# A change to a kernel

A Trainium2 kernel in Tile. Each change is traced through the code before it is run; then its result is given, and at the end why.

## The kernel

This version passes the check below. Lines that stand in the diff are not repeated here, as marked.

~~~python
from collections import deque
from contextlib import ExitStack
import concourse.bass as bass
import concourse.tile as tile
from concourse import bass_isa, mybir
from concourse._compat import with_exitstack
from concourse.masks import make_identity
F32 = mybir.dt.float32
I32 = mybir.dt.int32
U8 = mybir.dt.uint8
AF = mybir.ActivationFunctionType
ALU = mybir.AluOpType
AX = mybir.AxisListType
PSUM = bass.MemoryType.PSUM
DRAM = bass.MemoryType.DRAM
# ... lines 16 to 21 stand in the diff
LN_EPS = 1e-5
COS_EPS = 1e-4
TINY = 1e-37
MAGIC = 1597463007.0
@with_exitstack
def gnn_stack(ctx: ExitStack, tc: tile.TileContext, a: dict, N: int, out: bass.AP):
    nc = tc.nc
    NT = (N + P - 1) // P
    NP = NT * P
    NB = (NP + CH - 1) // CH
    LASTP = N - (NT - 1) * P
    assert LASTP == P - 1
    def bw(b):
        return min(CH, NP - b * CH)
    def tiles_of(b):
        return range(4 * b, min(4 * b + 4, NT))
    const = ctx.enter_context(tc.tile_pool(name="const", bufs=1))
    big = ctx.enter_context(tc.tile_pool(name="big", bufs=1))
    wts = ctx.enter_context(tc.tile_pool(name="wts", bufs=1))
    cols = ctx.enter_context(tc.tile_pool(name="cols", bufs=2))
    mpool = ctx.enter_context(tc.tile_pool(name="mpool", bufs=2))
    work = ctx.enter_context(tc.tile_pool(name="work", bufs=2))
    dram = ctx.enter_context(tc.tile_pool(name="dram", bufs=1, space=DRAM))
    ps_o = ctx.enter_context(tc.tile_pool(name="ps_o", bufs=5, space=PSUM))
    ps_b = ctx.enter_context(tc.tile_pool(name="ps_b", bufs=3, space=PSUM))
    def bank(name):
        return ps_b.tile([P, CH], F32, tag="pb", name=name)
    ident = const.tile([P, P], F32, name="ident")
    make_identity(nc, ident)
    ones = const.tile([P, P], F32, name="ones")
    nc.vector.memset(ones, 1.0)
    ispad = ident[:, P - 1 : P]
    notpad = const.tile([P, 1], F32, name="notpad")
    nc.vector.tensor_scalar(
        notpad, ispad, -1.0, 1.0, ALU.mult, ALU.add
    )
    V = [
        [big.tile([P, D + 1], F32, name=f"v{i}_{t}") for t in range(NT)]
        for i in range(2)
# ... lines 61 to 67 stand in the diff
        return t
    def load_w(name, pool=wts, tag=None):
        src = a[name].rearrange("(h p) n -> p h n", p=P)
        return load("w_" + name, [P, 2, a[name].shape[1]], src, pool, tag)
    w = {}
    def rsqrt(dst, v, n):
        g = cols.tile([P, n], I32, tag="rs_g", name="rs_g")
        nc.vector.tensor_scalar(g, v.bitcast(I32), -0.5, MAGIC, ALU.mult, ALU.add)
        y = g.bitcast(F32)
        vh = cols.tile([P, n], F32, tag="rs_v", name="rs_v")
        nc.vector.tensor_scalar(vh, v, -0.5, None, ALU.mult)
        for k in range(3):
            q = cols.tile([P, n], F32, tag="rs_q", name="rs_q")
            nc.vector.tensor_tensor(q, y, y, ALU.mult)
            nc.vector.tensor_tensor(q, q, vh, ALU.mult)
            z = dst if k == 2 else cols.tile([P, n], F32, tag="rs_y", name="rs_y")
# ... lines 84 to 90 stand in the diff
                nc.tensor.matmul(
                    pr[:, s * D : (s + 1) * D],
                    ac[:, h, s : s + 1].to_broadcast([P, P]),
                    wt[:, h, :],
                    start=(h == 0),
                    stop=(h == 1),
                )
# ... lines 98 to 106 stand in the diff
        wk = load_w("l2_wk", wts, "scratch2")
        bq = load("bq", [P, 2], a["l2_bq"])
        w["v"] = load_w("l2_wvt")
# ... lines 110 to 115 stand in the diff
                nc.tensor.matmul(
                    pg[:, f * D : (f + 1) * D],
                    wq[:, h, f * P : (f + 1) * P],
                    wk[:, h, :],
                    start=(h == 0),
                    stop=(h == 1),
# ... lines 122 to 127 stand in the diff
                nc.tensor.matmul(
                    pu[:, f : f + 1],
                    wk[:, h, f * P : (f + 1) * P],
                    bq[:, h : h + 1],
                    start=(h == 0),
                    stop=(h == 1),
                )
        u = wts.tile([P, 2], F32, tag="u", name="u")
        nc.scalar.copy(u, pu[:, :2])
        w["G"], w["u"] = G, u
# ... lines 138 to 143 stand in the diff
                nc.tensor.matmul(
                    pw[:, f * D : (f + 1) * D],
                    w0t[:, h, f * P : (f + 1) * P],
                    w1[:, h, :],
                    start=(h == 0),
                    stop=(h == 1),
# ... lines 150 to 155 stand in the diff
                nc.tensor.matmul(
                    pw[:, f * D : (f + 1) * D],
                    w1[:, h, f * P : (f + 1) * P],
                    w0t[:, h, :],
                    start=(h == 0),
                    stop=(h == 1),
# ... lines 162 to 173 stand in the diff
        xT = work.tile([P, 2, CH], F32, tag="x4k", name="xT", bufs=2)
        nc.sync.dma_start(
            xT[:, :, :wd],
            a["xT"].rearrange("(h p) n -> p h n", p=P)[:, :, g * CH : g * CH + wd],
        )
        xTs[g] = xT
    def load_x(g):
        for t in tiles_of(g):
            nc.sync.dma_start(V[0][t][:, :D], a["x"][t * P : (t + 1) * P, :])
    def prep0(g):
        wd = bw(g)
        xT = xTs[g]
        ts_ = tiles_of(g)
        ss = cols.tile([P, 2, 4], F32, tag="ss", name="ss")
        if len(ts_) < 4:
            nc.vector.memset(ss, 1.0)
        qks = []
        for k, t in enumerate(ts_):
            pm = bank("pqk")
            for h in range(2):
                nc.tensor.matmul(
                    pm[:, : 2 * H],
                    xT[:, h, k * P : (k + 1) * P],
                    w["qk"][:, h, :],
# ... lines 198 to 232 stand in the diff
    masks = {}
    def new_mask(b):
        return mpool.tile([P, NT * CH], U8, tag="mask", name="mask")
    def mask(b, j, n=1):
        wd = bw(b)
        return masks[b][:, j * wd : (j + n) * wd]
    def fetch_mask(b):
        m = new_mask(b)
        nc.sync.dma_start(m[:, : NT * bw(b)], mask_d[b])
# ... lines 242 to 248 stand in the diff
        nc.sync.dma_start(st[:, : 2 * wd], src[:, j * wd : (j + 2) * wd])
        stages[b, j] = st
    def take_adj(b, j):
        wd = bw(b)
        st = stages.pop((b, j))[:, : 2 * wd]
        nc.vector.tensor_scalar(mask(b, j, 2), st, 0, None, ALU.is_gt)
        if j == 0:
            adj_sum[b] = work.tile([P, 2 * CH], I32, tag="acc", name="acc", bufs=1)
            nc.scalar.copy(adj_sum[b][:, : 2 * wd], st)
        else:
            acc = adj_sum[b][:, : 2 * wd]
            nc.vector.tensor_tensor(acc, acc, st, ALU.add)
    anyadj = {}
# ... lines 262 to 268 stand in the diff
        n = len(tiles_of(b))
        pa = bank("pasum")
        for k in range(n):
            nc.tensor.matmul(
                pa[:, k : k + 1],
                af[:, k * P : (k + 1) * P],
                ones[:, :1],
                start=True,
                stop=True,
            )
        am = cols.tile([P, 4], F32, tag="am0", name="am0")
        nc.vector.tensor_scalar(am[:, :n], pa[:, :n], 0.0, 0.5, ALU.is_gt, ALU.mult)
# ... lines 281 to 287 stand in the diff
        return e
    def weights0(b, j):
# ... lines 290 to 297 stand in the diff
            FT[j // 4][:, 0, (j % 4) * P : (j % 4 + 1) * P],
            FT[b][:, 1, :wd],
            start=True,
            stop=True,
        )
        t_ = work.tile([P, CH], F32, tag="a", name="ex", bufs=3)
        nc.scalar.activation(t_[:, :wd], ps[:, :wd], AF.Exp)
        return masked(b, j, t_)
    gq = {}
    def block2(b):
        wd = bw(b)
        g = work.tile([P, 2, CH], F32, tag="x4k", name="gT", bufs=2)
        for o in range(2):
            pm = bank("pgq")
            for h in range(2):
                nc.tensor.matmul(
                    pm[:, :wd],
                    w["G"][:, h, o * P : (o + 1) * P],
                    FT[b][:, h, :wd],
                    start=(h == 0),
                    stop=(h == 1),
                )
            nc.scalar.activation(
                g[:, o, :wd], pm[:, :wd], AF.Identity, bias=w["u"][:, o : o + 1]
            )
            yield
        gm = cols.tile([P, 2], F32, tag="gm", name="gm")
        nc.vector.tensor_reduce(
            gm, g[:, :, :wd], AX.X, ALU.max, apply_absolute_value=True
        )
        nc.vector.tensor_tensor(gm, gm, gm, ALU.mult)
        g1 = cols.tile([P, 1], F32, tag="g1", name="g1")
        nc.vector.tensor_tensor(g1, gm[:, 0:1], gm[:, 1:2], ALU.add)
        yield
        pn = bank("pn")
        nc.tensor.matmul(pn[:, :1], ones, g1, start=True, stop=True)
        yield
        n2 = cols.tile([P, 1], F32, tag="n2", name="n2")
        nc.vector.tensor_scalar(n2, pn[:, :1], TINY, None, ALU.max)
        off = cols.tile([P, 1], F32, tag="off", name="off")
        rsqrt(off, n2, 1)
        nc.vector.tensor_tensor(off, off, n2, ALU.mult)
        nc.vector.tensor_scalar(off, off, -1.0, 80.0, ALU.mult, ALU.add)
        nc.vector.tensor_scalar(off, off, 0.0, None, ALU.min)
        gq[b] = g, off
    def weights2(b, j):
        wd = bw(b)
        g, off = gq[b]
        ps = bank("ps")
        for h in range(2):
            nc.tensor.matmul(
                ps[:, :wd],
                FT[j // 4][:, h, (j % 4) * P : (j % 4 + 1) * P],
                g[:, h, :wd],
                start=(h == 0),
                stop=(h == 1),
            )
        t_ = work.tile([P, CH], F32, tag="a", name="ex", bufs=3)
        nc.scalar.activation(
            t_[:, :wd], ps[:, :wd], AF.Exp, bias=off, scale=1.0 / D**0.5
        )
        return masked(b, j, t_)
    class Gat:
        def __init__(self, key):
            self.row = w["row_" + key]
            self.sd = cols.tile([P, 2, NT], F32, tag="sd", name="sd")
            self.th = cols.tile([P, NT], F32, tag="th", name="th")
            self.rh = cols.tile([P, NT], F32, tag="rh", name="rh")
            self.nrh = cols.tile([P, NT], F32, tag="nrh", name="nrh")
            self.u = {}
        def scores(self, t, x):
            for i in range(2):
                jk = work.tile([P, D], F32, tag="ejunk", name="ejunk", bufs=2)
                nc.vector.tensor_tensor_reduce(
                    jk,
                    x,
                    self.row[:, i, :],
                    1.0,
                    0.0,
                    ALU.mult,
                    ALU.add,
                    self.sd[:, i, t : t + 1],
                )
        def shift(self, n):
            mx = cols.tile([P, 2], F32, tag="mx", name="mx")
            nc.vector.tensor_reduce(mx, self.sd[:, :, :n], AX.X, ALU.max)
            am = cols.tile([P, 2], F32, tag="am", name="am")
            nc.gpsimd.partition_all_reduce(am, mx, P, bass_isa.ReduceOp.max)
            self.nd = cols.tile([P, 1], F32, tag="nd", name="nd")
            self.nc = cols.tile([P, 1], F32, tag="ncs", name="ncs")
            self.ub = cols.tile([P, 1], F32, tag="ub", name="ub")
            nc.vector.tensor_scalar(self.nd, am[:, 1:2], -BETA, None, ALU.mult)
            nc.vector.tensor_tensor(self.nc, am[:, 0:1], am[:, 1:2], ALU.add)
            nc.vector.tensor_scalar(
                self.nc, self.nc, -BETA, 60.0, ALU.mult, ALU.add
            )
            nc.vector.tensor_scalar(self.nc, self.nc, 0.0, None, ALU.min)
            nc.vector.tensor_tensor(self.ub, self.nc, self.nd, ALU.subtract)
        def keys(self, lo, hi):
            d = self.sd[:, 1, lo:hi]
            nc.scalar.activation(self.th[:, lo:hi], d, AF.Exp, bias=self.nd)
            nc.scalar.activation(
                self.rh[:, lo:hi], d, AF.Exp, bias=self.nc, scale=ALPHA
            )
            nc.vector.tensor_scalar(
                self.nrh[:, lo:hi], self.rh[:, lo:hi], -1.0, None, ALU.mult
            )
        def block(self, b):
            wd = bw(b)
            pb = bank("pbc")
            for k, t in enumerate(tiles_of(b)):
                nc.tensor.transpose(
                    pb[:, k * P : (k + 1) * P],
                    self.sd[:, 0, t : t + 1].to_broadcast([P, P]),
                    ident,
                )
            u = work.tile([P, CH], F32, tag="u", name="u", bufs=2)
            nc.scalar.activation(
                u[:, :wd], pb[:, :wd], AF.Exp, bias=self.ub, scale=BETA
            )
            self.u[b] = u
        def weights(self, b, j):
            wd = bw(b)
            t_ = work.tile([P, CH], F32, tag="a", name="re", bufs=3)
            nc.scalar.activation(
                t_[:, :wd],
                self.u[b][:, :wd],
                AF.Relu,
# ... lines 426 to 432 stand in the diff
                self.rh[:, j : j + 1],
                mask(b, j),
                ALU.add,
                ALU.mult,
            )
            return e
    class Sum:
        def __init__(self):
            self.acc = cols.tile([P, D], F32, tag="xsum", name="xsum")
# ... lines 442 to 483 stand in the diff
                nc.vector.tensor_scalar(
                    z_[:, k : k + 1], pos[k][:, D : D + 1], TINY, None, ALU.max
                )
# ... lines 487 to 511 stand in the diff
                    pl[:, k * P : (k + 1) * P],
# ... lines 513 to 604 stand in the diff
                    for k, t in enumerate(ts_):
                        nc.tensor.transpose(
                            pt[:, k * P : (k + 1) * P],
# ... lines 608 to 615 stand in the diff
                L.gat_next.keys(ts_[0], NT)
        elif b == NB - 2 and L.gat_next is not None:
            L.gat_next.shift(ts_[-1] + 1)
# ... lines 619 to 632 stand in the diff
    ]
    for i in range(2):
# ... lines 635 to 643 stand in the diff
                next(pending[0])
                return
            except StopIteration:
                pending.popleft()
    def ahead(L, b):
        if L.is_gat:
            L.gat.block(b)
# ... lines 651 to 732 stand in the diff
def kernel(**inputs):
    import numpy as np
    import concourse.bacc as bacc
    from concourse.bass_utils import run_bass_kernel_spmd
    g = {k: np.asarray(v) for k, v in inputs.items()}
    N = g["x"].shape[0]
    NT = (N + P - 1) // P
    NP = NT * P
    x = np.zeros((NP, D), np.float32)
    x[:N] = g["x"]
    adj = np.zeros((NP, NP), np.int32)
    adj[:N, :N] = g["adj"].T
    nf = NP // CH
    def blocks(cols, n, wd):
        return cols.reshape(NT, P, n, wd).transpose(2, 1, 0, 3).reshape(n, P, NT * wd)
    def acol(v):
        return np.asarray(v).reshape(2, 2, P).transpose(2, 1, 0)
    arrays = {
        "x": x,
        "xT": x.T,
        "adj_a": blocks(adj[:, : nf * CH], nf, CH),
        "adj_z": blocks(adj[:, nf * CH :], 1, NP - nf * CH)[0],
        "l0_wqk": np.concatenate([g["L0_gnn_Wq"].T, g["L0_gnn_Wk"].T], axis=1),
        "l1_w": g["L1_gnn_W"],
        "l1_wt": g["L1_gnn_W"].T,
        "a_1": acol(g["L1_gnn_a"]),
        "l2_wq": g["L2_gnn_Wq"],
        "l2_wk": g["L2_gnn_Wk"],
        "l2_wvt": g["L2_gnn_Wv"].T,
        "l2_bq": g["L2_gnn_bq"].reshape(2, P).T,
        "l2_bv": g["L2_gnn_bv"],
        "l3_w0t": g["L3_gnn_W0"].T,
        "l3_w1": g["L3_gnn_W1"],
        "a_3a": acol(g["L3_gnn_a1"]),
        "l3_w2": g["L3_gnn_W2"],
        "l3_w2t": g["L3_gnn_W2"].T,
        "a_3b": acol(g["L3_gnn_a2"]),
        "l3_w3": g["L3_gnn_W3"],
        "l3_w3t": g["L3_gnn_W3"].T,
        "a_3c": acol(g["L3_gnn_a3"]),
    }
    arrays = {"in_" + k: np.ascontiguousarray(v) for k, v in arrays.items()}
    nc = bacc.Bacc("TRN2", target_bir_lowering=False, num_devices=1)
    aps = {
        k[3:]: nc.dram_tensor(
            k, v.shape, mybir.dt.from_np(v.dtype), kind="ExternalInput"
        ).ap()
        for k, v in arrays.items()
    }
    o = nc.dram_tensor("out_x", g["x"].shape, F32, kind="ExternalOutput").ap()
    with tile.TileContext(nc) as tc:
        gnn_stack(tc, aps, N, o)
    r = run_bass_kernel_spmd(nc, [arrays], core_ids=[0])
    return r.results[0]["out_x"]
~~~

## The check

Each version is built for the chip and then run in the instruction-level simulator with its race detector on. The run must end, and the outputs must be finite and agree with the reference within bounds. A version can fail by a data race, a semaphore race, a deadlock, NaN or inf, wrong values, a read of memory that it has not written, or a refusal by the build. The simulator fills memory that was never written with NaN and refuses most reads of bytes that still belong to an earlier tile. Tile gives a tile its slot at its first write; tiles of one tag take their slots in the order in which the code first writes them, while other ready work may be reordered; a deadlock over slots is found when the kernel is built.

## Change 1, to the kernel above

~~~diff
--- before.py
+++ after.py
@@ -16,6 +16,7 @@
 P = 128
 D = 256
 H = 128
+LA = 2
 CH = 512
 ALPHA = 0.01
 BETA = 1.0 - ALPHA
@@ -61,7 +62,10 @@
     ]
     FT = [big.tile([P, 2, CH], F32, name=f"ft{g}") for g in range(NB)]
     mask_d = [dram.tile([P, NT * bw(b)], U8, name=f"mask_d{b}") for b in range(NB)]
-    x3_d = [dram.tile([P, D], F32, name=f"x3_d{t}") for t in range(NT)]
+    x_d = {
+        k: [dram.tile([P, D], F32, name=f"x{k}_d{t}") for t in range(NT)]
+        for k in ("2", "3c")
+    }
     def load(name, shape, src, pool=wts, tag=None):
         t = pool.tile(shape, F32, tag=tag or name, name=name)
         nc.sync.dma_start(t, src)
@@ -84,7 +88,7 @@
             nc.vector.scalar_tensor_tensor(z, q, 1.5, y, ALU.add, ALU.mult)
             y = z
     def gat_rows(key, wt):
-        ac = load("a_" + key, [P, 2, 2], a["a_" + key])
+        ac = w["a_" + key]
         pr = bank("pr")
         for s in range(2):
             for h in range(2):
@@ -98,9 +102,13 @@
         r = wts.tile([P, 2, D], F32, tag="row_" + key, name="row_" + key)
         nc.scalar.copy(r.rearrange("p s d -> p (s d)"), pr)
         w["row_" + key] = r
+    def load_a(key):
+        w["a_" + key] = load("a_" + key, [P, 2, 2], a["a_" + key])
     def setup1():
         w["1"] = load_w("l1_w")
         wt = load_w("l1_wt", wts, "scratch0")
+        load_a("1")
+        yield
         gat_rows("1", wt)
     def setup2():
         wq = load_w("l2_wq", wts, "scratch1")
@@ -110,6 +118,7 @@
         bv = wts.tile([P, D], F32, tag="bv", name="bv")
         nc.sync.dma_start(bv, a["l2_bv"].partition_broadcast(P))
         w["bv"] = bv
+        yield
         pg = bank("pg")
         for f in range(2):
             for h in range(2):
@@ -122,6 +131,7 @@
                 )
         G = wts.tile([P, 2, D], F32, tag="G", name="G")
         nc.scalar.copy(G.rearrange("p s d -> p (s d)"), pg)
+        yield
         pu = bank("pu")
         for f in range(2):
             for h in range(2):
@@ -138,6 +148,8 @@
     def setup3a():
         w0t = load_w("l3_w0t", wts, "scratch1")
         w1 = load_w("l3_w1", wts, "scratch2")
+        load_a("3a")
+        yield
         pw = bank("pw")
         for f in range(2):
             for h in range(2):
@@ -150,6 +162,8 @@
                 )
         w01 = wts.tile([P, 2, D], F32, tag="w01", name="w01")
         nc.scalar.copy(w01.rearrange("p s d -> p (s d)"), pw)
+        w["3a"] = w01
+        yield
         pw = bank("pwt")
         for f in range(2):
             for h in range(2):
@@ -162,12 +176,18 @@
                 )
         w01t = wts.tile([P, 2, D], F32, tag="scratch0", name="w01t")
         nc.scalar.copy(w01t.rearrange("p s d -> p (s d)"), pw)
-        w["3a"] = w01
+        yield
         gat_rows("3a", w01t)
     def setup3(key, n):
         w[key] = load_w(f"l3_w{n}")
         wt = load_w(f"l3_w{n}t", wts, "scratch1")
+        load_a(key)
+        yield
         gat_rows(key, wt)
+    def setups():
+        for g in (setup1(), setup2(), setup3a(), setup3("3b", 2), setup3("3c", 3)):
+            yield from g
+            yield
     xTs = {}
     def load_xT(g):
         wd = bw(g)
@@ -198,35 +218,43 @@
                     start=(h == 0),
                     stop=(h == 1),
                 )
-            qk = work.tile([P, 2 * H], F32, tag="qk", name="qk", bufs=5)
-            nc.vector.tensor_copy(qk, pm[:, : 2 * H])
-            sq = work.tile([P, H], F32, tag="sq0", name="sq0", bufs=1)
-            nc.scalar.activation(
-                sq, pm[:, :H], AF.Square, accum_out=ss[:, 0, k : k + 1]
-            )
-            s = qk[:, H:]
-            jk = work.tile([P, H], F32, tag="sq1", name="sq1", bufs=1)
-            nc.vector.tensor_tensor_reduce(
-                jk, s, s, 1.0, 0.0, ALU.mult, ALU.add, ss[:, 1, k : k + 1]
-            )
+            tag, bufs = ("y", 6) if g % 2 else ("qk", 4)
+            qk = work.tile([P, 2 * H], F32, tag=tag, name="qk", bufs=bufs)
+            if g == 1:
+                nc.scalar.copy(qk, pm[:, : 2 * H])
+            else:
+                nc.vector.tensor_copy(qk, pm[:, : 2 * H])
+            for i in range(2):
+                s = qk[:, i * H : (i + 1) * H]
+                c = ss[:, i, k : k + 1]
+                jk = work.tile([P, H], F32, tag=f"sq{i}", name=f"sq{i}", bufs=1)
+                if g == 0 and i == 1:
+                    nc.vector.tensor_tensor_reduce(
+                        jk, s, s, 1.0, 0.0, ALU.mult, ALU.add, c
+                    )
+                else:
+                    nc.scalar.activation(jk, s, AF.Square, accum_out=c)
             qks.append(qk)
         yield
         sf = ss.rearrange("p i k -> p (i k)")
         nc.vector.tensor_scalar(sf, sf, COS_EPS * COS_EPS, None, ALU.max)
         rn = cols.tile([P, 8], F32, tag="rn", name="rn")
         rsqrt(rn, sf, 8)
-        yield
-        for i in (1, 0):
-            pt = bank("pqkT")
-            for k, t in enumerate(ts_):
+        for k in range(len(ts_)):
+            for i in (1, 0):
                 s = qks[k][:, i * H : (i + 1) * H]
                 c = rn[:, 4 * i + k : 4 * i + k + 1]
                 if i == 0:
                     nc.scalar.mul(s, s, c)
                 else:
                     nc.vector.tensor_scalar(s, s, c, None, ALU.mult)
+        yield
+        for i in (1, 0):
+            pt = bank("pqkT")
+            for k, t in enumerate(ts_):
+                s = qks[k][:, i * H : (i + 1) * H]
                 nc.tensor.transpose(pt[:, k * P : (k + 1) * P], s, ident)
-            if i == 1:
+            if i == 1 and g == 0:
                 nc.vector.tensor_copy(FT[g][:, i, :wd], pt[:, :wd])
             else:
                 nc.scalar.copy(FT[g][:, i, :wd], pt[:, :wd])
@@ -242,7 +270,11 @@
         return m
     adj_sum = {}
     stages = {}
-    def load_adj(b, j):
+    adj_order = deque((b, j) for b in range(NB) for j in range(0, NT, 2))
+    def load_adj():
+        if not adj_order:
+            return
+        b, j = adj_order.popleft()
         wd = bw(b)
         st = work.tile([P, 2 * CH], I32, tag="stage", name="stage", bufs=3)
         src = a["adj_a"][b] if wd == CH else a["adj_z"]
@@ -262,7 +294,7 @@
     def sum_adj(b):
         wd = bw(b)
         acc = adj_sum.pop(b)
-        af = work.tile([P, CH], F32, tag="e", name="af", bufs=4)
+        af = work.tile([P, CH], F32, tag="e", name="af", bufs=5)
         nc.vector.tensor_tensor(
             af[:, :wd], acc[:, :wd], acc[:, wd : 2 * wd], ALU.add
         )
@@ -281,7 +313,7 @@
         anyadj[b] = am
     def masked(b, j, t_):
         wd = bw(b)
-        e = work.tile([P, CH], F32, tag="e", name="e", bufs=4)
+        e = work.tile([P, CH], F32, tag="e", name="e", bufs=5)
         nc.vector.scalar_tensor_tensor(
             e[:, :wd], t_[:, :wd], 0.0, mask(b, j), ALU.add, ALU.mult
         )
@@ -290,8 +322,7 @@
         wd = bw(b)
         if j % 2 == 0:
             take_adj(b, j)
-            if j + 4 < NT:
-                load_adj(b, j + 4)
+            load_adj()
         ps = bank("ps")
         nc.tensor.matmul(
             ps[:, :wd],
@@ -426,7 +457,7 @@
                 bias=self.nrh[:, j : j + 1],
                 scale=self.th[:, j : j + 1],
             )
-            e = work.tile([P, CH], F32, tag="e", name="e", bufs=4)
+            e = work.tile([P, CH], F32, tag="e", name="e", bufs=5)
             nc.vector.scalar_tensor_tensor(
                 e[:, :wd],
                 t_[:, :wd],
@@ -442,42 +473,30 @@
             nc.gpsimd.memset(self.acc, 0.0)
         def add(self, t, x):
             r = LASTP if t == NT - 1 else P
-            nc.gpsimd.tensor_tensor(self.acc[:r], self.acc[:r], x[:r], ALU.add)
+            nc.vector.tensor_tensor(self.acc[:r], self.acc[:r], x[:r], ALU.add)
         def close(self, v):
             pm = bank("pmean")
             nc.tensor.matmul(pm[:, :D], ones, self.acc, start=True, stop=True)
             row = work.tile([P, D], F32, tag="mrow", name="mrow", bufs=1)
             nc.scalar.mul(row, pm[:, :D], 1.0 / N)
             nc.sync.dma_start(v[P - 1 : P, :D], row[P - 1 : P, :])
-    def layernorm(ys, dsts):
-        n = len(ys)
-        st = cols.tile([P, 4, 2], F32, tag="st", name="st")
-        for k, y in enumerate(ys):
-            bn = cols.tile([P, nc.vector.BN_STATS_DIM], F32, tag="bn", name="bn")
-            nc.vector.bn_stats(bn, y)
-            nc.vector.bn_aggr(st[:, k, :], bn)
-        yield
-        v = cols.tile([P, 4], F32, tag="var", name="var")
-        nc.vector.tensor_scalar(v[:, :n], st[:, :n, 1], LN_EPS, None, ALU.add)
-        r = cols.tile([P, 4], F32, tag="rstd", name="rstd")
-        rsqrt(r[:, :n], v[:, :n], n)
-        yield
-        for k, y in enumerate(ys):
-            nc.vector.tensor_scalar(
-                dsts[k], y, st[:, k, 0:1], r[:, k : k + 1], ALU.subtract, ALU.mult
-            )
-    def elu_parts(src):
-        e = work.tile([P, D], F32, tag="elu_e", name="elu_e", bufs=2)
-        nc.vector.tensor_scalar(e, src, 0.0, None, ALU.min)
-        nc.scalar.activation(e, e, AF.Exp)
-        return e
     def finish(L, b, pos):
         cur, nxt = V[L.i % 2], V[(L.i + 1) % 2]
         ts_ = list(tiles_of(b))
+        n = len(ts_)
+        wd = bw(b)
+        st = cols.tile([P, 4, 2], F32, tag="st", name="st")
         ys = []
+        def stats(k):
+            bn = cols.tile([P, nc.vector.BN_STATS_DIM], F32, tag="bn", name="bn")
+            nc.vector.bn_stats(bn, ys[k])
+            nc.vector.bn_aggr(st[:, k, :], bn)
+        def follow(ks, vals):
+            for k in ks:
+                L.sum.add(ts_[k], vals[k])
+                if L.gat_next is not None:
+                    L.gat_next.scores(ts_[k], vals[k])
         if L.key == "0":
-            wd = bw(b)
-            n = len(ts_)
             am = anyadj.pop(b)[:, :n]
             z_ = cols.tile([P, 4], F32, tag="zc", name="zc")
             for k in range(n):
@@ -487,25 +506,25 @@
             c1 = cols.tile([P, 4], F32, tag="c1", name="c1")
             nc.vector.reciprocal(c1[:, :n], z_[:, :n])
             nc.vector.tensor_tensor(c1[:, :n], c1[:, :n], am, ALU.mult)
-            ys = []
             for k in range(n):
                 y = work.tile([P, D], F32, tag="y", name="y", bufs=6)
                 nc.scalar.mul(y, pos[k][:, :D], c1[:, k : k + 1])
                 ys.append(y)
             yield
+            z0 = cols.tile([P, 4], F32, tag="z0", name="z0")
+            nc.vector.tensor_scalar(z0[:, :n], z_[:, :n], 0.1, None, ALU.is_lt)
+            if b == NB - 1:
+                nc.vector.tensor_tensor(
+                    z0[:, n - 1 : n], z0[:, n - 1 : n], notpad, ALU.mult
+                )
             c2 = cols.tile([P, 4], F32, tag="c2", name="c2")
             nc.vector.tensor_scalar(c2[:, :n], am, -1.0, 2.0, ALU.mult, ALU.add)
             for k, t in enumerate(ts_):
                 nc.vector.scalar_tensor_tensor(
                     ys[k], cur[t][:, :D], c2[:, k : k + 1], ys[k], ALU.mult, ALU.add
                 )
-            z0 = cols.tile([P, 4], F32, tag="z0", name="z0")
-            nc.vector.tensor_scalar(z0[:, :n], z_[:, :n], 0.1, None, ALU.is_lt)
-            if b == NB - 1:
-                nc.vector.tensor_tensor(
-                    z0[:, n - 1 : n], z0[:, n - 1 : n], notpad, ALU.mult
-                )
-            yield
+                if k % 2:
+                    yield
             pl = bank("plone")
             for k in range(n):
                 nc.tensor.transpose(
@@ -513,92 +532,117 @@
                     z0[:, k : k + 1].to_broadcast([P, P]),
                     ident,
                 )
+            for k in range(n):
+                stats(k)
+                if k % 2:
+                    yield
             q = P - 32
             m = mask(b, NT - 1)[q:]
             nc.vector.scalar_tensor_tensor(
                 m, pl[q:, :wd], ispad[q:], m, ALU.mult, ALU.add
             )
             nc.sync.dma_start(mask_d[b], masks[b][:, : NT * wd])
-            yield
         else:
             p4 = work.tile([P, 4, D], F32, tag="stage", name="p4", bufs=3)
-            ps_ = [p4[:, k, :] for k in range(4)]
             for k, t in enumerate(ts_):
                 ri = cols.tile([P, 1], F32, tag="ri", name="ri", bufs=4)
                 nc.vector.tensor_scalar(
                     ri, pos[k][:, D : D + 1], TINY, None, ALU.max
                 )
                 nc.vector.reciprocal(ri, ri)
-                nc.scalar.mul(ps_[k], pos[k][:, :D], ri)
-            if L.key == "3c":
+                nc.scalar.mul(p4[:, k, :], pos[k][:, :D], ri)
+            if L.key in x_d:
                 x4 = work.tile([P, 4, D], F32, tag="stage", name="x4", bufs=3)
                 xr = [x4[:, k, :] for k in range(4)]
                 for k, t in enumerate(ts_):
-                    nc.sync.dma_start(xr[k], x3_d[t])
+                    nc.sync.dma_start(xr[k], x_d[L.key][t])
             else:
                 xr = [cur[t][:, :D] for t in ts_]
             yield
-            for k, t in enumerate(ts_):
+            es, pTs = {}, {}
+            def turned(k):
                 pt = bank("ppT")
                 for h in range(2):
                     nc.tensor.transpose(
-                        pt[:, h * P : (h + 1) * P], ps_[k][:, h * P : (h + 1) * P], ident
+                        pt[:, h * P : (h + 1) * P], p4[:, k, h * P : (h + 1) * P], ident
                     )
                 pT = work.tile([P, 2, P], F32, tag="pT", name="pT", bufs=2)
                 nc.vector.tensor_copy(pT.rearrange("p h n -> p (h n)"), pt[:, :D])
-                yield
-                pm = bank("pproj")
-                for h in range(2):
-                    nc.tensor.matmul(
-                        pm[:, :D],
-                        pT[:, h, :],
-                        w[L.w][:, h, :],
-                        start=(h == 0),
-                        stop=(h == 1),
-                    )
-                yield
-                src = pm[:, :D]
+                pTs[k] = pT
+            def projected(k):
                 if L.key == "2":
-                    tb = work.tile([P, D], F32, tag="z", name="tb", bufs=2)
-                    nc.vector.tensor_tensor(tb, src, w["bv"], ALU.add)
-                    src = tb
-                e = elu_parts(src)
+                    src = p4[:, k, :]
+                else:
+                    pm = bank("pproj")
+                    pT = pTs.pop(k)
+                    for h in range(2):
+                        nc.tensor.matmul(
+                            pm[:, :D],
+                            pT[:, h, :],
+                            w[L.w][:, h, :],
+                            start=(h == 0),
+                            stop=(h == 1),
+                        )
+                    src = pm[:, :D]
+                e = work.tile([P, D], F32, tag="elu_e", name="elu_e", bufs=2)
+                nc.vector.tensor_scalar(e, src, 0.0, None, ALU.min)
+                nc.scalar.activation(e, e, AF.Exp)
                 if L.hidden:
-                    z = work.tile([P, D], F32, tag="z", name="z", bufs=2)
-                    nc.vector.tensor_scalar(z, src, 0.0, None, ALU.max)
-                    x = nxt[t][:, :D]
-                    nc.vector.scalar_tensor_tensor(x, e, -1.0, z, ALU.add, ALU.add)
-                    L.sum.add(t, x)
-                    L.gat_next.scores(t, x)
+                    y = work.tile([P, D], F32, tag="y", name="z", bufs=6)
+                    nc.vector.tensor_scalar(y, src, 0.0, None, ALU.max)
                 else:
                     y = work.tile([P, D], F32, tag="y", name="y", bufs=6)
                     nc.vector.scalar_tensor_tensor(
                         y, src, 0.0, xr[k], ALU.max, ALU.add
                     )
-                    nc.vector.scalar_tensor_tensor(y, e, -1.0, y, ALU.add, ALU.add)
-                    ys.append(y)
+                es[k] = e
+                ys.append(y)
+            def activated(k):
+                e, y = es.pop(k), ys[k]
+                x = nxt[ts_[k]][:, :D] if L.hidden else y
+                nc.vector.scalar_tensor_tensor(x, e, -1.0, y, ALU.add, ALU.add)
+                if L.hidden:
+                    follow([k], {k: x})
+                else:
+                    stats(k)
+            for p in range(n + 2):
+                if p >= 2:
+                    activated(p - 2)
+                if 1 <= p <= n:
+                    projected(p - 1)
+                if p < n and L.key != "2":
+                    turned(p)
                 yield
         if not L.hidden:
-            if L.key == "3c":
+            v = cols.tile([P, 4], F32, tag="var", name="var")
+            nc.vector.tensor_scalar(v[:, :n], st[:, :n, 1], LN_EPS, None, ALU.add)
+            r = cols.tile([P, 4], F32, tag="rstd", name="rstd")
+            rsqrt(r[:, :n], v[:, :n], n)
+            yield
+            if L.key in ("1", "3c"):
                 o4 = work.tile([P, 4, D], F32, tag="stage", name="o4", bufs=3)
-                dsts = [o4[:, k, :] for k in range(len(ts_))]
+                dsts = [o4[:, k, :] for k in range(n)]
             else:
                 dsts = [nxt[t][:, :D] for t in ts_]
-            yield from layernorm(ys, dsts)
+            for k, t in enumerate(ts_):
+                nc.vector.tensor_scalar(
+                    dsts[k],
+                    ys[k],
+                    st[:, k, 0:1],
+                    r[:, k : k + 1],
+                    ALU.subtract,
+                    ALU.mult,
+                )
+                if L.key == "3c":
+                    q = LASTP if t == NT - 1 else P
+                    nc.sync.dma_start(out[t * P : t * P + q, :], dsts[k][:q])
+                elif L.key in ("1", "2"):
+                    nc.sync.dma_start(x_d["2" if L.key == "1" else "3c"][t], dsts[k])
+                if k == 1:
+                    yield
             if L.key == "3c":
-                for k, t in enumerate(ts_):
-                    r = LASTP if t == NT - 1 else P
-                    nc.sync.dma_start(out[t * P : t * P + r, :], dsts[k][:r])
                 return
             yield
-            for k, t in enumerate(ts_):
-                L.sum.add(t, dsts[k])
-                if L.gat_next is not None:
-                    L.gat_next.scores(t, dsts[k])
-                if L.key == "2":
-                    nc.sync.dma_start(x3_d[t], dsts[k])
-                if k % 2:
-                    yield
             if L.key == "1":
                 for h in range(2):
                     pt = bank("pxT")
@@ -608,8 +652,25 @@
                             dsts[k][:, h * P : (h + 1) * P],
                             ident,
                         )
-                    nc.scalar.copy(FT[b][:, h, : bw(b)], pt[:, : bw(b)])
-                    yield
+                    nc.scalar.copy(FT[b][:, h, :wd], pt[:, :wd])
+                yield
+                for k, t in enumerate(ts_):
+                    pm = bank("pv")
+                    for h in range(2):
+                        nc.tensor.matmul(
+                            pm[:, :D],
+                            FT[b][:, h, k * P : (k + 1) * P],
+                            w["v"][:, h, :],
+                            start=(h == 0),
+                            stop=(h == 1),
+                        )
+                    nc.vector.tensor_tensor(nxt[t][:, :D], pm[:, :D], w["bv"], ALU.add)
+                    if k % 2:
+                        yield
+                dsts = [nxt[t][:, :D] for t in ts_]
+            for k in range(0, n, 2):
+                follow((k, k + 1), dsts)
+                yield
         if b == NB - 1:
             L.sum.close(nxt[NT - 1])
             if L.gat_next is not None:
@@ -619,14 +680,14 @@
             yield
             L.gat_next.keys(0, ts_[-1] + 1)
     class Layer:
-        def __init__(self, i, key, gat=False, hidden=False, w_=None):
+        def __init__(self, i, key, gat=False, hidden=False):
             self.i, self.key, self.is_gat, self.hidden = i, key, gat, hidden
-            self.w = w_ or key
+            self.w = key
             self.gat = self.gat_next = self.sum = None
     layers = [
         Layer(0, "0"),
         Layer(1, "1", gat=True),
-        Layer(2, "2", w_="v"),
+        Layer(2, "2"),
         Layer(3, "3a", gat=True, hidden=True),
         Layer(4, "3b", gat=True, hidden=True),
         Layer(5, "3c", gat=True),
@@ -635,9 +696,6 @@
         for t in range(NT):
             nc.gpsimd.memset(V[i][t][:, D : D + 1], 1.0)
     pending = deque()
-    setups = deque(
-        [setup1, setup2, setup3a, lambda: setup3("3b", 2), lambda: setup3("3c", 3)]
-    )
     def advance():
         while pending:
             try:
@@ -651,82 +709,103 @@
             yield
         elif L.key == "2":
             yield from block2(b)
+    steps = [(L, b, j) for L in layers for b in range(NB) for j in range(NT)]
+    made = deque()
+    def make(s):
+        if s >= len(steps):
+            return
+        L, b, j = steps[s]
+        if L.is_gat:
+            made.append(L.gat.weights(b, j))
+        else:
+            made.append((weights0 if L.key == "0" else weights2)(b, j))
     w["qk"] = load_w("l0_wqk")
     load_xT(0)
-    load_adj(0, 0)
+    load_xT(1)
+    load_adj()
     load_x(0)
-    load_xT(1)
-    load_adj(0, 2)
+    load_adj()
     masks[0] = new_mask(0)
-    first = [prep0(g) for g in range(NB)]
-    next(first[0])
-    for _ in first[0]:
-        pass
-    next(first[1])
-    for L in layers:
+    prep = [prep0(0), prep0(1)]
+    next(prep[0])
+    next(prep[1])
+    next(prep[0])
+    next(prep[0], None)
+    for s in range(LA):
+        make(s)
+    prep.pop(0)
+    setup = setups()
+    pre = iter(())
+    for s, (L, b, j) in enumerate(steps):
         last = L.key == "3c"
-        for b in range(NB):
+        first = L.key == "0" and b == 0
+        if j == 0:
             pos = [
                 ps_o.tile([P, D + 1], F32, tag="po", name="po") for _ in tiles_of(b)
             ]
-            for j in range(NT):
-                if L.is_gat:
-                    e = L.gat.weights(b, j)
-                else:
-                    e = (weights0 if L.key == "0" else weights2)(b, j)
-                if L.key == "0" and b == 0:
-                    g = j // 4 + 1
-                    if g < NB:
-                        if j % 4 == 0:
-                            load_x(g)
-                            if g + 1 < NB:
-                                load_xT(g + 1)
-                            next(first[g])
-                        elif j % 4 == 1:
-                            for _ in first[g]:
-                                pass
-                        elif j % 4 == 2 and g + 1 < NB:
-                            next(first[g + 1])
-                if L.key == "0" and j == NT - 1:
-                    sum_adj(b)
-                for k in range(len(pos)):
-                    nc.tensor.matmul(
-                        pos[k],
-                        e[:, k * P : (k + 1) * P],
-                        V[L.i % 2][j],
-                        start=(j == 0),
-                        stop=(j == NT - 1),
-                    )
+        if first:
+            g = (j + 4) // 4
+            if g < NB:
+                if j % 4 == 0 and g > 1:
+                    next(prep[0])
+                elif j % 4 == 0:
+                    load_x(1)
+                    load_xT(2)
+                    next(prep[0])
+                    next(prep[0], None)
+                    prep[0] = prep0(2)
+                elif j % 4 == 1 and g > 1:
+                    next(prep[0], None)
+                    prep[0] = prep0(g + 1) if g + 1 < NB else None
+                elif j % 4 == 2 and g + 1 < NB:
+                    load_x(g + 1)
+                    if g + 2 < NB:
+                        load_xT(g + 2)
+                    next(prep[0])
+        make(s + LA)
+        for k in range(len(pos)):
+            nc.tensor.matmul(
+                pos[k],
+                made[0][:, k * P : (k + 1) * P],
+                V[L.i % 2][j],
+                start=(j == 0),
+                stop=(j == NT - 1),
+            )
+        made.popleft()
+        if L.key == "0" and j == NT - 1 - LA:
+            sum_adj(b)
+        advance()
+        if L.key == "0" and b < NB - 1:
+            if j == 8:
+                masks[b + 1] = new_mask(b + 1)
+        elif j == 8 and not (last and b == NB - 1):
+            nb = (b + 1) % NB
+            masks[nb] = fetch_mask(nb)
+        if L.key == "0" and b >= 1 and j % 3 == 1:
+            next(setup, None)
+        nl, nb = (L, b + 1)
+        if nb == NB:
+            nl, nb = (None if last else layers[L.i + 1]), 0
+        start = 14 if nl is not None and nl.key == "2" else 20
+        if j == 20:
+            while pending:
                 advance()
-                if L.key == "0" and b < NB - 1:
-                    if j == 8:
-                        masks[b + 1] = new_mask(b + 1)
-                    if j in (22, 24):
-                        load_adj(b + 1, j - 22)
-                elif j == 8 and not (last and b == NB - 1):
-                    nb = (b + 1) % NB
-                    masks[nb] = fetch_mask(nb)
-                if L.key == "0" and b >= 1 and j in (4, 14) and setups:
-                    setups.popleft()()
-                nl, nb = (L, b + 1) if b + 1 < NB else (None if last else layers[L.i + 1], 0)
-                start = 14 if nl is not None and nl.key == "2" else 22
-                if j == 22:
-                    while pending:
-                        advance()
-                if j == start and nl is not None and nl.key != "0":
-                    pre = ahead(nl, nb)
-                if j >= start and nl is not None and nl.key != "0":
-                    next(pre, None)
+        if nl is not None and nl.key != "0":
+            if j == start:
+                pre = ahead(nl, nb)
+            if j >= start:
+                next(pre, None)
+        if j == NT - 1:
             if b == 0 and not last:
                 nl = layers[L.i + 1]
                 L.sum = Sum()
-                while setups and "row_" + nl.key not in w and nl.is_gat:
-                    setups.popleft()()
                 if nl.is_gat:
+                    if nl.key == "1":
+                        while "row_1" not in w:
+                            next(setup)
                     nl.gat = Gat(nl.key)
                     L.gat_next = nl.gat
-            gen = finish(L, b, pos)
-            pending.append(gen)
+            pending.append(finish(L, b, pos))
             advance()
     while pending:
         advance()
~~~

### Trace

1. Hunks in order.
 - `LA = 2`: a lookahead constant.
 - `x_d`: two sets of DRAM tiles, "2" and "3c", replace `x3_d`.
 - `load_a` takes the `a_*` loads out of `gat_rows`; setup1, setup2, setup3a and setup3 become generators chained by `setups`.
 - `prep0`: tags "y" (6) and "qk" (4); squares read `qk` in SBUF; scaling moves before the second yield.
 - `load_adj` pops `adj_order`; tag "e" goes from 4 to 5 slots.
 - `Sum.add` moves from GpSimd to Vector.
 - `finish` is rewritten: `stats`, `follow`, a three-stage projection loop, and value projection `pv` at the end of layer "1".
 - The main loop is flattened over `steps`, with `make(s + LA)`, `prep` and `setup` advanced by `j`.

2. Sizes. `LASTP == P - 1` fixes N = 128·NT − 1. N is not printed; 3327 fits, with NT = 26, NP = 3328, NB = 7 and a last block of wd = 256 with two tiles. That value is an assumption used for the hand runs; an even NT above 20 is needed anyway by the pairs of `take_adj` and by `j == 20`.

3. Does FT exist before each lookahead reads it in layer 0? Before the loop, `prep0(0)` gets three `next` calls (two yields, then the end), so FT[0] is written before `make(0)` and `make(1)`. At j=0, g=1: `prep0(1)` gets its second and third `next`, so FT[1] is written; its first reader is `make` of j=4, at step 2. At j=2, `prep0(2)` runs its matmuls; j=4 normalises, j=5 writes FT[2]; the reader of j=8 is at step 6. At the end, `prep0(6)` starts at j=18, normalises at j=20, writes FT[6] at j=21, and `make` of j=24 runs at step 22. Every write precedes its read, those in the loop by a step or more.

4. x and xT loads. "x4k" has two slots. `load_xT(2)` at j=0 follows the matmuls on xT(0); `load_xT(3)` at j=2 follows those on xT(1), since `next(prep[1])` ran before the loop; `load_xT(6)` is issued at j=14 and read at j=18. `load_x(6)` at j=18 is used at j=24.

5. Tags "qk" and "y". prep 0, 2, 4, 6 take four (last two) "qk" slots and prep 1, 3, 5 four of the six "y" slots. prep 2 begins after prep 0 has emitted its last transposes, prep 3 after prep 1. The finish of block 0 takes "y" only after all prep. No circular wait arises.

6. Adjacency stage. Two loads are outstanding; each even `make` takes one and loads one, in the same (b, j) order, so three slots hold. `acc` has one slot: is block b+1's first copy written before `sum_adj(b)` has read? `sum_adj(b)` is called at j = 23, after `make` of j=25 at that step, while `take_adj(b+1, 0)` comes with `make` at j=24. `take_adj(b, 24)` was at step 22, so the sum is complete. "e": at most three made tiles plus `af` in five slots.

7. Masks, two slots. In layer 0 `masks[b+1]` is created at j=8 and first written at j=24. The finish of block b writes `mask_d[b]` in its sixth advance: one at j=25, then j=0 to 4. So `fetch_mask(0)` at block 6, j=8 follows the last use of block 5's mask. For block 6 (n=2) the store comes by j=2 of layer 1, ahead of the fetch at j=8.

8. PSUM. "po" has five slots; both branches of `finish` read every `pos` before their first yield, and that advance is made at j=25. "pb" has three: `pl` is held over two yields and `pn` over one, leaving two banks for the short-lived `ps`, `pr`, `pg`, `pt` and `pm`, each of whose readers follows it directly. Groups inside one bank run one after another, in disjoint columns; the Trainium skill's PSUM rule that a `first_mm` clears bits and not data leaves finished columns intact.

9. Layer boundary. `make` at j=24 of block 6 builds step (next layer, 0, 0). For a GAT layer it needs `u[0]`, `th` and `rh`: `shift` and `keys(0, 24)` end block 5's finish, drained at j=20 before `ahead` runs in the same step. Keys 24 and 25 come from block 6's finish, drained at j=20 of the next layer, ahead of `make` of j=24 at step 22. `V[..][24]` and `V[..][25]` are read at steps 24 and 25. For layer "2", `block2` starts at j=14 and sets `gq` on its fifth `next`, j=18, before j=24.

10. Setups. `row_1` is forced at the end of block 0 by `while "row_1" not in w`; the other eleven pieces take the j%3==1 steps of blocks 1 and 2. `scratch0` is rewritten by `w01t` after `l1_wt` was read in `gat_rows`; `scratch1` and `scratch2` are reloaded after `pg` and `pu` were emitted. `w["a_" + key]` is written by `load_a` before each `gat_rows`.

11. Is the moved value projection equal? Layer "1" now writes `nxt = x·Wv + bv`, and `follow` sums those rows, so the pad row is the mean of v. Weights divided by their sum commute with the linear map, bias included. FT[b] is the stationary operand with features on partitions, matching `w["v"]`. The residual is the unprojected o4, stored to `x_d["2"]` and read as `x_d[L.key]` in layer "2"; layer "2" stores `x_d["3c"]`, read in "3c". Both agree in name and order.

12. The projection loop. At trip p: `activated(p-2)`, `projected(p-1)`, `turned(p)`. For n=4, p runs 0 to 5, giving activated 0 to 3. One or two tiles of "elu_e" and "pT" are live, with two slots each. "stage" in "3c" holds p4, x4 and o4: three slots, and the previous finish is drained by j=20. For n=2, `follow((0, 1), dsts)` still indexes both tiles.

13. Operands. `Sum.add` on Vector takes two SBUF inputs starting at partition 0, the same quadrant, as the skill page on VectorE asks. `pv` has one PSUM input. Space: "e" adds 2 KiB per partition, "qk" drops 1 KiB and "z" drops 2 KiB, so the total falls. In hidden layers `st` is never written; nothing reads it, so only the builder's handling of an untouched tile is left.

14. Forecast. No fault found. The riskiest new access is the lookahead across a layer's end, closed by `while pending: advance()` at j=20 before `ahead`, and for layer "2" by the earlier start at 14. The version is expected to pass.

Verdict before the run: it passes the check (chance of passing: 88 in 100).

### Result

The version passed the check. It also gave the right result on a Trainium2 chip.

## Why change 1 passed

A near version deadlocked:

~~~text
DeadlockException: Deadlock detected!
Tile xsum_6626 (needed by I-6627, InstMemset from kernel.py::472) is waiting for a slot of tag 'xsum' (without tag= or offset=, a tile's tag is its name) of pool 'cols' (bufs=2); all of that tag's slots are held by xsum_1165, xsum_4002.
Tile qk_325 (needed by I-326, InstTensorCopy from kernel.py::223) is waiting for a slot of tag 'qk' (without tag= or offset=, a tile's tag is its name) of pool 'work' (bufs=5); all of that tag's slots are held by qk_279, qk_288, qk_297, qk_306, qk_316.
[cut]
~~~

From that version to this one:

~~~diff
--- before.py
+++ after.py
@@ -219,5 +219,6 @@
                     stop=(h == 1),
                 )
-            qk = work.tile([P, 2 * H], F32, tag="qk", name="qk", bufs=5)
+            tag, bufs = ("y", 6) if g % 2 else ("qk", 4)
+            qk = work.tile([P, 2 * H], F32, tag=tag, name="qk", bufs=bufs)
             if g == 1:
                 nc.scalar.copy(qk, pm[:, : 2 * H])
@@ -772,5 +773,5 @@
             )
         made.popleft()
-        if L.key == "0" and j == NT - 2:
+        if L.key == "0" and j == NT - 1 - LA:
             sum_adj(b)
         advance()
~~~

It could most easily have broken at the start. `next(prep[0])` and `next(prep[1])` both run before `prep[0]` resumes, so four `qk` tiles of `prep0(0)` are still needed when `prep0(1)` writes four more. The tiles of `prep0(0)` are freed only by its scaling and transposes, which are issued later.

The near version gave all eight one tag with `bufs=5`. Its message fits: five holders, `qk_279` to `qk_316` (likely four of `prep0(0)` and one of `prep0(1)`), and `qk_325`, the second tile of `prep0(1)`, waiting.

The other half of the cycle is not in the printed message. Likely it is PSUM: the three "pb" banks fill with the products of `prep0(1)` for its second to fourth tiles, and the `pqkT` bank that would free `qk` comes later in that tag. The `xsum` entry is likely a later consequence. The second hunk moves `sum_adj(b)` from j = 24 to j = 23, so that the one `acc` slot is read in the code before `take_adj(b+1, 0)` writes it; the printed part of the message does not name `acc`, so the run does not show whether that hunk was needed.

`tag, bufs = ("y", 6) if g % 2 else ("qk", 4)` keeps it right: each group's four tiles fit their own slots, so no copy waits on the other group. The deciding rule, from the check's text, is that tiles of one tag take slots in code order; the message confirms the waiting. The near version did not get through the build; this one passed and also ran correctly on a chip.

The trace in hindsight. Step 5 decided the case: it recounts four "qk" slots for the even groups and "four of the six" "y" slots for the odd ones, and `prep0(2)` does start only after `prep0(0)` has ended. It does not add up the four plus four tiles alive together before the loop, nor link them to the three "pb" banks, which is the danger the near version shows. Step 14 placed the main risk at the layer's end instead. Step 2's N is an assumption, stated as such. The result settles the doubt in step 13 about the untouched `st` in hidden layers: the build accepted it.

To carry over. When a change interleaves two generators that share a pool tag, count the tiles of both that are alive before the first one's releasing instructions are issued, and check whether those instructions need PSUM slots that the waiting generator already holds.
